# A change to a kernel

A Trainium2 kernel in raw Bass. Each change is traced through the code before it is run; then its result is given, and at the end why.

## The inputs

The reference program's inputs, by name, type and shape:

~~~text
x: float32 [4, 512, 512]
ctx_1024: float32 [4, 512, 256]
fside_BxSx2_0: float32 [4, 512, 2]
L0_attn_Wq: float32 [512, 512]
L0_attn_Wk: float32 [512, 512]
L0_attn_Wv: float32 [512, 512]
L0_attn_Wbeta: float32 [16, 512]
L0_attn_Wg1: float32 [32, 512]
L0_attn_Wg2: float32 [512, 32]
L0_attn_g_norm: float32 [512]
L0_attn_Wo: float32 [512, 512]
L0_xattn_in_proj_w: float32 [512, 256]
L0_xattn_conv_w: float32 [512, 1, 4]
L0_xattn_conv_b: float32 [512]
L0_xattn_x_proj_w: float32 [48, 512]
L0_xattn_dt_proj_w: float32 [512, 16]
L0_xattn_dt_proj_b: float32 [512]
L0_xattn_A_log: float32 [512, 16]
L0_xattn_D: float32 [512]
L0_ffn_up_weight: float32 [2048, 512]
L0_ffn_down_weight: float32 [512, 2048]
L0_ffn_up_scale: float32 [2048]
L0_ffn_down_scale: float32 [512]
L0_ffn_output_scale: float32 [1]
L1_attn_w_qkv: float32 [512, 1536]
L1_attn_b_qkv: float32 [1536]
L1_attn_pool_q: float32 [4, 512]
L1_attn_w_lm_qkv: float32 [512, 1536]
L1_attn_b_lm_qkv: float32 [1536]
L1_attn_w_lm_out: float32 [512, 512]
L1_attn_b_lm_out: float32 [512]
L1_attn_w_l2t_q: float32 [512, 512]
L1_attn_b_l2t_q: float32 [512]
L1_attn_w_l2t_out: float32 [512, 512]
L1_attn_b_l2t_out: float32 [512]
L1_attn_w_lm_kv: float32 [512, 1024]
L1_attn_b_lm_kv: float32 [1024]
L1_attn_w_out: float32 [512, 512]
L1_attn_b_out: float32 [512]
L1_attn_w_gate: float32 [512, 32]
L1_attn_b_gate: float32 [32]
L1_xattn_Wq: float32 [512, 512]
L1_xattn_Wkv: float32 [256, 1024]
L1_xattn_Wout: float32 [512, 512]
L1_xattn_bout: float32 [512]
L1_ffn_w1: float32 [1408, 512]
L1_ffn_w2: float32 [1408, 512]
L1_ffn_w3: float32 [512, 1408]
~~~

## The kernel

This version passes the check below. Parts that the changes do not touch are left out, as marked.

~~~python
from contextlib import ExitStack
import numpy as np
import concourse.bass as bass
from concourse import mybir
F32 = mybir.dt.float32
BF16 = mybir.dt.bfloat16
ALU = mybir.AluOpType
ACT = mybir.ActivationFunctionType
AX = mybir.AxisListType
P = 128
B, L, D = 4, 512, 512
T = L // P
C = D // P
BANK = 512
LN_EPS = 1e-5
class Signals:
    SHARED = ("x", "tokens", "x_read", "residual", "pool_step", "stored", "normed", "var", "std", "stats", "aggregated", "dve_step", "act_step", "filled",
              "emptied_by_act", "emptied_by_dve", "weights", "late")
    def __init__(self, nc, ctx, stages, per):
        self.nc, self.ctx, self.stages, self.per = nc, ctx, stages, per
# ... lines 21 to 26 left out
    def __getitem__(self, name):
        sem = self.bases.get(name, (name, 0))[0]
        if sem not in self.sems:
            self.sems[sem] = self.ctx.enter_context(self.nc.semaphore(sem))
# ... lines 31 to 34 left out
class Engine:
    def __init__(self, e, name, signals):
        self.e, self.name, self.s, self.b = e, name, signals, 0
    def at(self, name, k=None):
        per = self.s.per.get(name, 1)
        k = per if k is None else k
        return self.s[name], self.b * per + (self.s.base(name) + k)
    def at_all(self, name):
        return self.s[name], self.s.base(name) + self.s.per.get(name, 1)
    def at_last_turn(self, name):
        return self.at(name, 0)
    def up(self, name, by=1):
        sem = self.s[name]
        self.s.risen[name] += by
        return sem, by
    def up_step(self, stage):
        return self.up(f"{stage}_{self.name}_step")
    def at_step(self, stage):
        name = f"{stage}_{self.name}_step"
        return self.at(name, self.s.risen[name])
class Ring:
    def __init__(self, stage, ps, first, count, plan, width=1):
        self.stage, self.ps, self.first, self.count, self.width = stage, ps, first, count, width
        self.index, self.by, per = {}, [], {}
        for i, (name, eng) in enumerate(plan):
            per[eng] = per.get(eng, 0) + 1
            self.index[name] = i
            self.by.append((eng, per[eng]))
        self.per = per
    def bank(self, name):
        at = self.first + self.index[name] % self.count * self.width
        return self.ps[:, at, :] if self.width == 1 else self.ps[:, at:at + self.width, :]
    def at_free(self, pe, name):
        i = self.index[name]
        if i >= self.count:
            eng, k = self.by[i - self.count]
        else:
            last = max(j for j in range(len(self.by)) if j % self.count == i)
            eng, k = self.by[last][0], 0
        return pe.at(f"{self.stage}_emptied_by_{eng}", k)
    def at_filled(self, eng, name):
        return eng.at(f"{self.stage}_filled", self.index[name] + 1)
    def at_emptied(self, eng, name):
        by, k = self.by[self.index[name]]
        return eng.at(f"{self.stage}_emptied_by_{by}", k)
    def at_all_emptied(self, pe):
        return [pe.at(f"{self.stage}_emptied_by_{eng}", k) for eng, k in self.per.items()]
    def fill(self, pe, name):
        rise = pe.up(f"{self.stage}_filled")
        assert pe.s.risen[f"{self.stage}_filled"] == self.index[name] + 1, name
        return rise
    def empty(self, eng, name):
        rise = eng.up(f"{self.stage}_emptied_by_{eng.name}")
        assert (eng.name, eng.s.risen[f"{self.stage}_emptied_by_{eng.name}"]) == self.by[self.index[name]], name
        return rise
class Arena:
    def __init__(self, tensor, start=0):
        self.t, self.at = tensor, start
    def __call__(self, *shape, dt=F32):
        n = int(np.prod(shape))
# ... lines 95 to 97 left out
        assert self.at <= self.t.shape[1], self.at
        if dt != F32:
            v = v.bitcast(dt)
        if len(shape) > 1:
            names = "abcdef"[:len(shape)]
            v = v.rearrange(f"p ({' '.join(names)}) -> p {' '.join(names)}",
                            **{n: s for n, s in zip(names[1:], shape[1:])})
        return v
def spread(ap, axis, n):
    a = ap.unsqueeze(axis)
    shape = list(a.shape)
    shape[axis] = n
    return a.broadcast_to(shape)
def load_weight(eng, name, dst, src):
    eng.e.dma_start(dst, src.rearrange("(c p) n -> p c n", p=P)).then_inc(*eng.up(name, 16))
# ... lines 113 to 116 left out
        ps = ring.bank(("xT", t))
# ... lines 118 to 120 left out
def act_copy_tiles(act, ring, name, dst):
    for t in range(T):
        act.e.wait_ge(*ring.at_filled(act, (name, t)))
        ps = ring.bank((name, t))
        act.e.activation(
            dst[:, :, t * P:(t + 1) * P], ps.rearrange("p (c n) -> p c n", c=C), ACT.Copy).then_inc(*ring.empty(act, (name, t)))
def pe_project(pe, ring, name, lhsT, rhs, chunks, n=BANK, first=None):
    pe.e.wait_ge(*ring.at_free(pe, name))
    ps = ring.bank(name)
    m = lhsT(0).shape[-1]
    for k in range(chunks):
        ins = pe.e.matmul(ps[:m, :n], lhsT(k), rhs(k), start=(k == 0), stop=(k == chunks - 1))
        if k == 0 and first:
            ins.then_inc(*pe.up(first))
    ins.then_inc(*ring.fill(pe, name))
def pe_narrow(pe, ring, name, xT, w, n):
    pe.e.wait_ge(*ring.at_free(pe, name))
    ps = ring.bank(name)
# ... lines 139 to 173 left out
def sp_load_x(sp, stage, x, src):
    sp.e.wait_ge(*sp.at_last_turn(f"{stage}_stored"))
    sp.e.wait_ge(*sp.at_all(f"{stage}_weights"))
    sp.e.dma_start(x, src[sp.b].rearrange("(t p) d -> p t d", p=P)).then_inc(*sp.up(f"{stage}_x", 16))
def pool_load_x(pool, stage, x, src):
    pool.e.wait_ge(*pool.at_last_turn(f"{stage}_x_read"))
    pool.e.dma_start(x, src[pool.b].rearrange("(t p) d -> p t d", p=P)).then_inc(*pool.up(f"{stage}_tokens", 16))
def sp_load_residual(sp, stage, xr, src):
    sp.e.wait_ge(*sp.at_last_turn(f"{stage}_stored"))
# ... lines 183 to 200 left out
class Delta(Stage):
# ... lines 202 to 206 left out
    def __init__(self, io, carve, ps, x_in, x_out):
# ... lines 208 to 219 left out
        s.K = carve(T, D)
# ... lines 221 to 223 left out
        s.R = carve(T, 2, D)
# ... lines 225 to 230 left out
        s.A = carve(T, s.G, P)
# ... lines 232 to 247 left out
        plan = [(("xT", t), "act") for t in range(T)]
# ... lines 249 to 336 left out
    def pe_turn(self, pe):
        s, e, R = self, pe.e, self.ring
# ... lines 339 to 341 left out
        for t in range(T):
            pe_project(pe, R, ("k", t), lambda k: s.xT[:, k, tile(t)], lambda k: s.wk[:, k, :], C,
                       first=None if t else "delta_x_read")
        for c in range(C):
            pe_project(pe, R, ("q", c), lambda k: s.wq[:, k, tile(c)], lambda k: s.xT[:, k, :], C)
        pe.e.wait_ge(*R.at_free(pe, "beta"))
        ps = R.bank("beta")
# ... lines 349 to 353 left out
        pe_project(pe, R, "g1", lambda k: s.wg1[:, k, :], lambda k: s.xT[:, k, :], C)
        pe.e.wait_ge(*pe.at("delta_k_unit"))
        for t in range(T):
            pe.e.wait_ge(*R.at_free(pe, ("kT", t)))
            ps = R.bank(("kT", t))
            for c in range(C):
                ins = e.transpose(ps[:, tile(c)], s.K[:, t, tile(c)], s.ident)
# ... lines 361 to 373 left out
        for t in range(T):
            pe_project(pe, R, ("v", t), lambda k: s.xT[:, k, tile(t)], lambda k: s.wv[:, k, :], C)
        pe.e.wait_ge(*R.at_emptied(pe, "g1"))
        for t in range(T):
            pe_project(pe, R, ("g2", t), lambda k: s.g1[:s.HD, tile(t)], lambda k: s.wg2[:s.HD, :], 1)
        for c in range(C):
# ... lines 380 to 417 left out
            for name, t0 in (("mn", 0), ("mn2", 2)):
                for h in range(2):
# ... lines 420 to 422 left out
                    for t in range(2):
                        k = s.K[rows, t0 + t, tile(c)]
# ... lines 425 to 473 left out
        for t in range(T):
            pe_project(pe, R, ("y", t), lambda k: s.xT[:, k, tile(t)], lambda k: s.wo[:, k, :], C)
    def act_turn(self, act):
        s, e, R = self, act.e, self.ring
        act_copy_tiles(act, R, "xT", s.xT)
        for t in range(T):
            act.e.wait_ge(*R.at_filled(act, ("k", t)))
            ps = R.bank(("k", t))
            e.activation(s.K[:, t, :], ps, ACT.Silu).then_inc(*R.empty(act, ("k", t)))
# ... lines 483 to 489 left out
        ps = R.bank("beta")
        e.activation(s.beta.rearrange("p t h -> p (t h)"), ps[:, :T * s.H], ACT.Sigmoid).then_inc(*R.empty(act, "beta"))
        act.e.wait_ge(*R.at_filled(act, "g1"))
        ps = R.bank("g1")
        e.activation(s.g1[:s.HD, :], ps[:s.HD, :], ACT.Copy).then_inc(*R.empty(act, "g1"))
# ... lines 495 to 507 left out
        for c in range(C):
            for t in range(T):
                act.e.wait_ge(*R.at_filled(act, ("nt", c, t)))
                ps = R.bank(("nt", c, t))
                e.activation(s.NT[:, t, :, :], ps.rearrange(
                    "p (g n) -> p g n", g=s.G), ACT.Copy).then_inc(*R.empty(act, ("nt", c, t)))
# ... lines 514 to 517 left out
            e.activation(s.WT, ps, ACT.Copy).then_inc(*R.empty(act, ("wT", c)))
# ... lines 519 to 529 left out
    def dve_turn(self, dve):
        s, e, R = self, dve.e, self.ring
        st = "delta"
        heads = lambda v: v.rearrange("p t (h d) -> p t h d", d=s.HD)
        dve.e.wait_ge(*R.at_emptied(dve, ("k", T - 1)))
        e.tensor_tensor(s.sq, s.K, s.K, ALU.mult).then_inc(*dve.up_step(st))
# ... lines 536 to 542 left out
        for t in range(T):
            e.tensor_tensor(heads(s.K)[:, t], heads(s.K)[:, t], spread(s.ss[:, t, :], 2, s.HD),
# ... lines 545 to 549 left out
        for t in range(T):
            e.tensor_tensor(s.R[:, t, 1, :].rearrange("p (h d) -> p h d", d=s.HD), heads(s.K)[:, t],
# ... lines 552 to 566 left out
            gram(0, i)
        dve.e.wait_ge(*dve.at_last_turn("delta_stored"))
        for t in range(T):
            dve.e.wait_ge(*R.at_filled(dve, ("v", t)))
            ps = R.bank(("v", t))
            ins = e.tensor_tensor(s.R[:, t, 0, :].rearrange("p (h d) -> p h d", d=s.HD),
                                  ps.rearrange("p (h d) -> p h d", d=s.HD),
                                  spread(s.beta[:, t, :], 2, s.HD), ALU.mult)
            ins.then_inc(*R.empty(dve, ("v", t)))
        for c in range(C):
            for t in range(T):
                dve.e.wait_ge(*R.at_filled(dve, ("y0", c, t)))
                ps = R.bank(("y0", c, t))
                e.tensor_copy(
                    s.Y0[:, t], ps[:, :2 * P].rearrange("p (u n) -> p u n", u=2)).then_inc(*R.empty(dve, ("y0", c, t)))
            dve.e.wait_ge(*R.at_emptied(dve, ("y0", c, T - 1)))
            for m in range(3):
                if m == 2 and c + 1 < C:
                    for t in range(T):
                        gram(c + 1, t)
                for t in range(T):
                    dve.e.wait_ge(*R.at_filled(dve, ("it", c, m, t)))
                    ps = R.bank(("it", c, m, t))
                    e.tensor_tensor(
                        s.X[:, t], s.Y0[:, t], ps[:, :2 * P].rearrange("p (u n) -> p u n", u=2), ALU.subtract).then_inc(*R.empty(dve, ("it", c, m, t)))
            for name, t0 in (("mn", 0), ("mn2", 2)):
                for h in range(2):
                    dve.e.wait_ge(*R.at_filled(dve, (name, c, h)))
                    ps = R.bank((name, c, h))
                    e.tensor_tensor(
                        s.MN[:, h, t0:t0 + 2].rearrange("p t u n -> p (t u) n"),
                        ps.rearrange("p (a n) -> p a n", n=P), spread(s.bm, 1, 4), ALU.mult).then_inc(*R.empty(dve, (name, c, h)))
            if c:
                dve.e.wait_ge(*R.at_filled(dve, ("o", c - 1, T - 1)))
            e.memset(s.S[:, 0, :], 0.0).then_inc(*dve.up("delta_s0"))
            dve.e.wait_ge(*dve.at("delta_s0", c + 1))
            dve.e.wait_ge(*R.at_emptied(dve, ("mn2", c, 1)))
            for i in range(7):
                if i:
                    dve.e.wait_ge(*R.at_emptied(dve, ("st", c, i - 1)))
                e.tensor_tensor(s.Sn, s.S[:, i, :], s.MN[:, i % 2, i // 2, 1, :], ALU.add).then_inc(*dve.up_step(st))
                dve.e.wait_ge(*dve.at_step(st))
                dve.e.wait_ge(*R.at_filled(dve, ("st", c, i)))
                ps = R.bank(("st", c, i))
                e.tensor_tensor(s.S[:, i + 1, :], s.Sn, ps[:, :P], ALU.subtract).then_inc(*R.empty(dve, ("st", c, i)))
                if c + 1 < C and i < T:
                    gram(c + 1, T + i)
            for t in range(T):
                dve.e.wait_ge(*R.at_filled(dve, ("dl", c, t)))
                ps = R.bank(("dl", c, t))
                e.tensor_tensor(s.dl[:, t, :], s.X[:, t, 0, :], ps[:, :P], ALU.subtract).then_inc(*R.empty(dve, ("dl", c, t)))
            if c == 0:
                dve.e.wait_ge(*R.at_emptied(dve, ("g2", T - 1)))
            for t in range(T):
                dve.e.wait_ge(*R.at_filled(dve, ("o", c, t)))
                ps = R.bank(("o", c, t))
                e.tensor_tensor(
                    s.og[:, t, c * P:(c + 1) * P], ps[:, :P], s.gate[:, t, c * P:(c + 1) * P], ALU.mult).then_inc(*R.empty(dve, ("o", c, t)))
            dve.e.wait_ge(*R.at_emptied(dve, ("o", c, T - 1)))
            og, sq = s.og[:, :, c * P:(c + 1) * P], s.Y0[:, :, 0, :]
            e.tensor_tensor(sq, og, og, ALU.mult).then_inc(*dve.up_step(st))
            dve.e.wait_ge(*dve.at_step(st))
            e.tensor_reduce(s.ss[:, :, c * s.G:(c + 1) * s.G], heads(sq), AX.X, ALU.add).then_inc(*dve.up_step(st))
            dve.e.wait_ge(*dve.at_step(st))
        e.tensor_scalar(s.ss, s.ss, 1.0 / s.HD, 1e-6, ALU.mult, ALU.add).then_inc(*dve.up("delta_og_squares"))
        dve.e.wait_ge(*dve.at("delta_og_root"))
        e.reciprocal(s.ss, s.ss).then_inc(*dve.up_step(st))
        dve.e.wait_ge(*dve.at_step(st))
        for t in range(T):
            e.tensor_tensor(heads(s.og)[:, t], heads(s.og)[:, t], spread(s.ss[:, t, :], 2, s.HD),
                                     ALU.mult).then_inc(*dve.up("delta_og"))
        dve.e.wait_ge(*dve.at("delta_residual"))
        for t in range(T):
            dve.e.wait_ge(*R.at_filled(dve, ("y", t)))
            ps = R.bank(("y", t))
            e.tensor_tensor(s.r[:, t, :], s.xr[:, t, :], ps, ALU.add).then_inc(*R.empty(dve, ("y", t)))
            dve.e.wait_ge(*R.at_emptied(dve, ("y", t)))
            s.norm.dve_tile(dve, s.r, t)
        s.norm.dve_finish(dve, s.r, s.r)
class Scan(Stage):
# ... lines 647 to 652 stand in the diff
        s.io, s.x_in, s.x_out, s.ps = io, x_in, x_out, ps
        s.wi, s.wx, s.wbc, s.wdt = carve(s.CC, D), carve(C, s.R), carve(C, 2 * s.N), carve(D)
        s.cw, s.cb, s.dtb, s.A, s.Dp = carve(C, s.K), carve(C), carve(C), carve(C, s.N), carve(C)
        s.sel = carve(2 * s.N, P, dt=BF16)
        s.ident = carve(P)
        s.x = carve(T, D)
        s.ctx = carve(s.CC, L)
        s.pad = s.K - 1
        s.up = carve(C, s.pad + L)
        s.u = carve(C, L)
        s.xd = carve(L)
        s.bc, s.bm, s.br = carve(L, dt=BF16), carve(L, dt=BF16), carve(2, L)
        s.dt = carve(C, L)
        s.dtu = carve(C, L)
        s.dA = carve(2, C, L)
        s.dBu = carve(2, C, L)
        s.h = carve(s.HS, C, L)
        s.hC = carve(s.HS, C, L)
        s.Bb, s.Cb = carve(s.ROWS, L), carve(s.ROWS, L)
        s.norm = Norm("scan", carve)
        s.v, s.e, s.w, s.lw = s.dBu[:, 0], s.dBu[:, 1], s.h[:, 0], s.h[:, 1]
# ... lines 674 to 680 stand in the diff
        s.ring = Ring("scan", ps, 0, 4, plan)
    def sp_before(self, sp):
        s, io, w = self, self.io, "scan_weights"
        load_weight(sp, w, s.wi, io["B_inT"])
        load_weight(sp, w, s.wx, io["B_xT"][:, :s.R])
        load_weight(sp, w, s.wbc, io["B_xT"][:, s.R:])
        sp.e.wait_ge(*sp.at_all("scan_wdt_zero"))
        sp.e.dma_start(s.wdt[:s.R, :], io["B_dtT"]).then_inc(*sp.up(w, 16))
        for dst, src in ((s.cw, "B_conv"), (s.cb, "B_convb"), (s.dtb, "B_dtb"), (s.A, "B_Alog"), (s.Dp, "B_D")):
            sp.e.dma_start(dst, io[src]).then_inc(*sp.up(w, 16))
        sp.e.dma_start(s.staged[:6 * s.N], io["c_select"]).then_inc(*sp.up("scan_select", 16))
        sp.e.dma_start(s.ident, io["c_masks"][:, 0, :]).then_inc(*sp.up(w, 16))
    def pe_before(self, pe):
        pe.e.wait_ge(*pe.at_all("scan_weights"))
        pe.e.wait_ge(*pe.at_all("scan_selectors"))
    def pool_before(self, pool):
        pool.e.memset(self.up[:, :, 0:self.pad], 0.0).then_inc(*pool.up("scan_zeros"))
        pool.e.memset(self.dA[:, :, :, 0:1], 0.0).then_inc(*pool.up("scan_zeros"))
        pool.e.memset(self.wdt, 0.0).then_inc(*pool.up("scan_wdt_zero"))
        pool.e.memset(self.xd, 0.0).then_inc(*pool.up("scan_zeros"))
        pool.e.wait_ge(*pool.at_all("scan_weights"))
    def act_before(self, act):
        act.e.wait_ge(*act.at_all("scan_weights"))
        act.e.wait_ge(*act.at_all("scan_zeros"))
        act.e.activation(self.A, self.A, ACT.Exp).then_inc(*act.up("scan_exp_a"))
    def dve_before(self, dve):
        dve.e.wait_ge(*dve.at_all("scan_weights"))
        dve.e.wait_ge(*dve.at_all("scan_zeros"))
        dve.e.wait_ge(*dve.at_all("scan_exp_a"))
        dve.e.tensor_scalar(self.A, self.A, -1.0, None, ALU.mult).then_inc(*dve.up("scan_a"))
        dve.e.wait_ge(*dve.at_all("scan_select"))
        dve.e.tensor_copy(self.sel[:6 * self.N].rearrange("p i n -> p (i n)"), self.staged[:6 * self.N]).then_inc(*dve.up("scan_selectors"))
        dve.e.wait_ge(*dve.at_all("scan_selectors"))
    def sp_turn(self, sp):
        s = self
        sp.e.wait_ge(*sp.at_last_turn("scan_normed"))
        sp.e.wait_ge(*sp.at_all("scan_weights"))
        sp.e.dma_start(s.x, s.x_in[sp.b].rearrange("(t p) d -> p t d", p=P)).then_inc(*sp.up("scan_x", 16))
        sp_store_x(sp, "scan", s.x_out, s.y)
    def pe_turn(self, pe):
# ... lines 721 to 735 stand in the diff
            pe_project(pe, R, ("dt", c), lambda k: s.wdt[:, tile(c)], lambda k: s.xd, 1)
        pe.e.wait_ge(*pe.at("scan_parts"))
        m = 6 * s.N
        def rows(n):
            for name, i in (("B", n), ("C", s.N + n)):
                pe_project(pe, R, (name, n), lambda k: s.sel[:m, i, :], lambda k: s.bc[:m, :], 1)
        rows(0)
        rows(1)
        rows(2)
        for n in range(s.N):
            if n + 3 < s.N:
                rows(n + 3)
            if n < s.N - 1:
                pe.e.wait_ge(*pe.at("scan_hC", n + 1))
            else:
                pe.e.wait_ge(*pe.at("scan_hC_last"))
            for c in range(C):
                ins = e.matmul(s.ps[:, 4 + c, :], s.ident, s.hC[:, n % s.HS, c, :], start=(n == 0), stop=(n == s.N - 1))
            ins.then_inc(*pe.up("scan_summed"))
        for t in range(T):
            pe.e.wait_ge(*R.at_free(pe, ("yT", t)))
        for c in range(C):
            pe.e.wait_ge(*pe.at("scan_yz", c + 1))
            for t in range(T):
                ins = e.transpose(R.bank(("yT", t))[:, tile(c)], s.yz[:, c, tile(t)], s.ident)
                if c == C - 1:
# ... lines 762 to 773 stand in the diff
        e.activation(s.xd[:s.R, :], ps[:s.R, :], ACT.Copy).then_inc(*R.empty(act, "xd"))
        for c in range(C):
            act.e.wait_ge(*R.at_emptied(act, ("dt", c)))
            e.activation(s.e[:, c], s.v[:, c], ACT.Abs).then_inc(*act.up("scan_abs"))
        for c in range(C):
            act.e.wait_ge(*act.at("scan_abs", c + 1))
            e.activation(s.e[:, c], s.e[:, c], ACT.Exp, scale=-1.0).then_inc(*act.up("scan_exp"))
        for c in range(C):
            act.e.wait_ge(*act.at("scan_one_plus", c + 1))
            e.activation(s.lw[:, c], s.w[:, c], ACT.Ln).then_inc(*act.up("scan_ln"))
        act.e.wait_ge(*act.at_all("scan_a"))
        def rows(n):
            if n >= s.ROWS:
                act.e.wait_ge(*act.at("scan_driven", n - s.ROWS + 1))
            act.e.wait_ge(*R.at_filled(act, ("B", n)))
            e.activation(s.Bb[:, n % s.ROWS, :], R.bank(("B", n)), ACT.Copy).then_inc(*R.empty(act, ("B", n)))
            if n >= s.ROWS:
                act.e.wait_ge(*act.at("scan_hC", n - s.ROWS + 1))
            act.e.wait_ge(*R.at_filled(act, ("C", n)))
            e.activation(s.Cb[:, n % s.ROWS, :], R.bank(("C", n)), ACT.Copy).then_inc(*R.empty(act, ("C", n)))
        rows(0)
        rows(1)
        for n in range(s.N):
            if n >= 2:
                act.e.wait_ge(*act.at("scan_scanned", n - 1))
            for c in range(C):
                if n == 0:
                    act.e.wait_ge(*act.at("scan_dt", c + 1))
                e.activation(s.dA[:, n % 2, c, 1:], s.dt[:, c, 1:], ACT.Exp,
                                      scale=s.A[:, c, n:n + 1]).then_inc(*act.up("scan_decay"))
            if n + 2 < s.N:
                rows(n + 2)
# ... lines 806 to 815 stand in the diff
            if n >= s.HS:
                pool.e.wait_ge(*pool.at("scan_summed", n - s.HS + 1))
# ... lines 818 to 834 stand in the diff
        e.tensor_copy(s.bc[:m], ps[:m]).then_inc(*dve.up_step(st))
        dve.e.wait_ge(*dve.at_step(st))
        e.tensor_tensor(s.br[:m, 0], ps[:m], s.bc[:m], ALU.subtract).then_inc(*R.empty(dve, "bc"))
        dve.e.wait_ge(*R.at_emptied(dve, "bc"))
        e.tensor_copy(s.bm[:m], s.br[:m, 0]).then_inc(*dve.up_step(st))
        dve.e.wait_ge(*dve.at_step(st))
        e.tensor_tensor(s.br[:m, 1], s.br[:m, 0], s.bm[:m], ALU.subtract).then_inc(*dve.up_step(st))
        dve.e.wait_ge(*dve.at_step(st))
        e.tensor_copy(s.bc[m:2 * m], s.bm[:m]).then_inc(*dve.up("scan_parts"))
        e.tensor_copy(s.bc[2 * m:3 * m], s.br[:m, 1]).then_inc(*dve.up("scan_parts"))
        for c in range(C):
            dve.e.wait_ge(*R.at_filled(dve, ("dt", c)))
            ps = R.bank(("dt", c))
            e.tensor_scalar(s.v[:, c, :], ps, s.dtb[:, c:c + 1], None, ALU.add).then_inc(*R.empty(dve, ("dt", c)))
        for c in range(C):
            dve.e.wait_ge(*dve.at("scan_exp", c + 1))
            e.tensor_scalar(s.w[:, c], s.e[:, c], 1.0, None, ALU.add).then_inc(*dve.up("scan_one_plus"))
        for c in range(C):
            dve.e.wait_ge(*dve.at("scan_one_plus", c + 1))
            e.scalar_tensor_tensor(s.e[:, c], s.w[:, c], 1.0, s.e[:, c], ALU.subtract, ALU.subtract).then_inc(*dve.up_step(st))
            dve.e.wait_ge(*dve.at_step(st))
            e.scalar_tensor_tensor(s.v[:, c], s.v[:, c], 0.0, s.e[:, c], ALU.max, ALU.subtract).then_inc(*dve.up_step(st))
        dve.e.wait_ge(*dve.at_step(st))
        for c in range(C):
            dve.e.wait_ge(*dve.at("scan_ln", c + 1))
            e.scalar_tensor_tensor(s.lw[:, c], s.w[:, c], 1.0, s.lw[:, c], ALU.is_gt, ALU.mult).then_inc(*dve.up_step(st))
            dve.e.wait_ge(*dve.at_step(st))
            e.tensor_tensor(s.dt[:, c], s.v[:, c], s.lw[:, c], ALU.add).then_inc(*dve.up("scan_dt"))
        dve.e.wait_ge(*dve.at("scan_dt"))
        e.tensor_tensor(s.dtu, s.dt, s.u, ALU.mult).then_inc(*dve.up_step(st))
        dve.e.wait_ge(*dve.at_step(st))
        def drive(n):
            dve.e.wait_ge(*R.at_emptied(dve, ("B", n)))
            e.tensor_tensor(s.dBu[:, n % 2], s.dtu, spread(s.Bb[:, n % s.ROWS, :], 1, C), ALU.mult).then_inc(*dve.up("scan_driven"))
        flat = lambda v: v.rearrange("p c l -> p (c l)")
        drive(0)
        for n in range(s.N):
            if n + 1 < s.N:
                if n:
                    dve.e.wait_ge(*dve.at("scan_scanned", n))
                drive(n + 1)
            dve.e.wait_ge(*dve.at("scan_decay", C * (n + 1)))
            dve.e.wait_ge(*dve.at("scan_driven", n + 1))
            if n >= s.HS:
                dve.e.wait_ge(*dve.at("scan_hC", n - s.HS + 1))
            e.tensor_tensor_scan(flat(s.h[:, n % s.HS]), flat(s.dA[:, n % 2]), flat(s.dBu[:, n % 2]),
                                          0.0, ALU.mult, ALU.add).then_inc(*dve.up("scan_scanned"))
        n = s.N - 1
        dve.e.wait_ge(*dve.at("scan_scanned"))
        dve.e.wait_ge(*dve.at("scan_summed", n - s.HS + 1))
        dve.e.wait_ge(*R.at_emptied(dve, ("C", n)))
        e.tensor_tensor(s.hC[:, n % s.HS], s.h[:, n % s.HS], spread(s.Cb[:, n % s.ROWS, :], 1, C), ALU.mult).then_inc(*dve.up("scan_hC_last"))
        dve.e.wait_ge(*dve.at("scan_summed"))
        dve.e.wait_ge(*dve.at("scan_gate"))
        for c in range(C):
            e.scalar_tensor_tensor(s.yz[:, c, :], s.u[:, c, :], s.Dp[:, c:c + 1], s.ps[:, 4 + c, :],
                                                ALU.mult, ALU.add).then_inc(*dve.up_step(st))
            dve.e.wait_ge(*dve.at_step(st))
            e.tensor_tensor(s.yz[:, c], s.yz[:, c], s.sz[:, c], ALU.mult).then_inc(*dve.up("scan_yz"))
        for t in range(T):
            dve.e.wait_ge(*R.at_filled(dve, ("yT", t)))
            ps = R.bank(("yT", t))
            e.tensor_tensor(s.r[:, t, :], s.x[:, t, :], ps, ALU.add).then_inc(*R.empty(dve, ("yT", t)))
            dve.e.wait_ge(*R.at_emptied(dve, ("yT", t)))
            s.norm.dve_tile(dve, s.r, t)
        dve.e.wait_ge(*dve.at_last_turn("scan_stored"))
        s.norm.dve_finish(dve, s.r, s.y)
def dve_split3(dve, stage, x, rest, parts):
    e = dve.e
    e.tensor_copy(parts[0], x).then_inc(*dve.up_step(stage))
    dve.e.wait_ge(*dve.at_step(stage))
    e.tensor_tensor(rest, x, parts[0], ALU.subtract).then_inc(*dve.up_step(stage))
    dve.e.wait_ge(*dve.at_step(stage))
    e.tensor_copy(parts[1], rest).then_inc(*dve.up_step(stage))
    dve.e.wait_ge(*dve.at_step(stage))
    return e.tensor_tensor(parts[2], rest, parts[1], ALU.subtract)
class SignFFN(Stage):
    name, pool_works = "sign", True
    F = 2048
    FC = F // P
# ... lines 915 to 918 left out
        s.up = carve(C, s.F, dt=BF16)
# ... lines 920 to 933 left out
        plan = [(("xT", t), "act") for t in range(T)] + [(("up", m), "act") for m in range(s.FC)]
# ... lines 935 to 971 left out
        s, e, R = self, pe.e, self.ring
# ... lines 973 to 997 left out
        s, e, R = self, act.e, self.ring
# ... lines 999 to 1006 left out
    def dve_turn(self, dve):
        s, e, R = self, dve.e, self.ring
# ... lines 1009 to 1016 left out
        dve.e.wait_ge(*dve.at_last_turn("sign_stored"))
# ... lines 1018 to 1026 left out
class Landmark(Stage):
# ... lines 1028 to 1078 left out
        plan = [(("xT", t), "act") for t in range(T)]
# ... lines 1080 to 1095 left out
        n, step = len(self.items), 0
# ... lines 1097 to 1160 left out
    def pool_turn(self, pool):
        s, e = self, pool.e
        pool_load_x(pool, "landmark", s.x, s.x_in)
        for i, (c, t) in enumerate(s.items):
# ... lines 1165 to 1175 left out
    def pe_small(self, pe, name, w, col0, src):
        s, e, R = self, pe.e, self.ring
        pe.e.wait_ge(*R.at_free(pe, (name, "rows")))
        ps = R.bank((name, "rows"))
# ... lines 1180 to 1186 left out
        e.transpose(R.bank(name)[:, :P], s.rows[:, s.SMALL.index(name) % 2, :], s.ident).then_inc(*R.fill(pe, name))
    def pe_pool_turn(self, pe, w):
        s, e, R = self, pe.e, self.ring
        pe.e.wait_ge(*pe.at(f"landmark_{w}_weights"))
        pe.e.wait_ge(*R.at_free(pe, (w, "T")))
        ps = R.bank((w, "T"))
# ... lines 1193 to 1196 left out
        s, e, R = self, pe.e, self.ring
# ... lines 1198 to 1209 left out
    def pe_landmarks(self, pe, step):
        s, e, R = self, pe.e, self.ring
# ... lines 1212 to 1230 left out
        elif step == "lv":
            pe.e.wait_ge(*pe.at("landmark_lm4", 1))
            pe_project(pe, R, "lv", rep, lambda k: s.wlm[:, k, 2 * D:], C)
# ... lines 1234 to 1290 left out
        else:
# ... lines 1292 to 1294 left out
            pe_project(pe, R, "gv", rep, lambda k: s.wkv[:, k, D:], C)
    def pe_turn(self, pe):
        s, e, R = self, pe.e, self.ring
# ... lines 1298 to 1301 left out
        for t in range(T):
# ... lines 1303 to 1306 left out
            pe_project(pe, R, ("v", t), lambda k: s.xT[:, k, tile(t)], lambda k: s.wqkv[:, k, 2 * D:], C)
        def turn(t):
            for i, name in enumerate(("qT", "kT")):
# ... lines 1310 to 1315 left out
        for t in range(T):
            for i, name in enumerate("qk"):
                pe_project(pe, R, (name, t), lambda k: s.xT[:, k, tile(t)],
# ... lines 1319 to 1388 left out
        for t in range(T):
            pe_project(pe, R, ("y", t), lambda k: s.xT[:, k, tile(t)], lambda k: s.wo[:, k, :], C)
    def act_turn(self, act):
        s, e, R = self, act.e, self.ring
        tile = lambda t: slice(t * P, (t + 1) * P)
        chunks = lambda ps: ps.rearrange("p (c n) -> p c n", c=C)
# ... lines 1395 to 1397 left out
        for t in range(T):
            if t == 0:
                act.e.wait_ge(*act.at_last_turn("landmark_stored"))
            for name, dst in (("qT", s.QT), ("kT", s.KT)):
                act.e.wait_ge(*R.at_filled(act, (name, t)))
                ps = R.bank((name, t))
                e.activation(dst[:, :, tile(t)], chunks(ps), ACT.Copy).then_inc(*R.empty(act, (name, t)))
# ... lines 1405 to 1407 left out
        def pool_copy(w):
            act.e.wait_ge(*R.at_filled(act, (w, "T")))
            e.activation(s.cT.rearrange("p a n -> p (a n)"), R.bank((w, "T")), ACT.Copy).then_inc(*R.empty(act, (w, "T")))
        def landmarks(step):
# ... lines 1412 to 1418 left out
            elif step == "lpT":
                act.e.wait_ge(*R.at_filled(act, "lpT"))
                e.activation(s.cT.rearrange("p a n -> p (a n)")[:, :8 * s.NL],
                             R.bank("lpT")[:, :8 * s.NL], ACT.Copy).then_inc(*R.empty(act, "lpT"))
            elif step == "loT":
                act.e.wait_ge(*R.at_filled(act, "loT"))
                e.activation(s.sm, R.bank("loT")[:, :C * s.NL].rearrange("p (c n) -> p c n", c=C),
                             ACT.Copy).then_inc(*R.empty(act, "loT"))
        pairs = lambda v: v.rearrange("p (g h k) -> p h g k", g=4, h=2)
        for what, i in s.local_order():
# ... lines 1429 to 1439 left out
            elif what == "t":
                act.e.wait_ge(*R.at_filled(act, ("t", i)))
                ps = R.bank(("t", i))
                e.activation(s.pT[:, i % 2].rearrange("p a n -> p (a n)"), ps, ACT.Copy).then_inc(*R.empty(act, ("t", i)))
            else:
                act.e.wait_ge(*R.at_filled(act, ("o", i)))
                ps = R.bank(("o", i))
                e.activation(s.lout[:, t, tile(c)], ps[:, :P], ACT.Copy).then_inc(*R.empty(act, ("o", i)))
        for what, i in s.global_order():
# ... lines 1449 to 1454 left out
            elif what == "gt":
# ... lines 1456 to 1459 left out
                e.activation(s.pT[:, i % 2].rearrange("p a n -> p (a n)"), ps, ACT.Copy).then_inc(*R.empty(act, ("gt", i)))
# ... lines 1461 to 1463 left out
        e, st = dve.e, "landmark"
# ... lines 1465 to 1473 left out
        s, e, R, st = self, dve.e, self.ring, "landmark"
        blocks = lambda v: v.rearrange("p (h n) -> p h n", h=s.NB)
        dve.e.wait_ge(*R.at_filled(dve, (w, "s")))
        ps = R.bank((w, "s"))
        ins = s.dve_shift(dve, s.cs[:, 0, :], ps, None, s.cmx[:, :s.NB], s.NB, s.S)
# ... lines 1479 to 1487 left out
        s, e, R, st = self, dve.e, self.ring, "landmark"
# ... lines 1489 to 1503 left out
        s, e, R, st = self, dve.e, self.ring, "landmark"
        s.dve_rows(dve, k_name)
        dve.e.wait_ge(*R.at_filled(dve, k_name))
        ps = R.bank(k_name)[:, :C * s.NL].rearrange("p (c n) -> p c n", c=C)
# ... lines 1508 to 1517 left out
        s, e, R = self, dve.e, self.ring
        dve.e.wait_ge(*R.at_filled(dve, v_name))
        ps = R.bank(v_name)
# ... lines 1521 to 1524 left out
    def dve_rows(self, dve, name):
        s, R = self, self.ring
        dve.e.wait_ge(*R.at_filled(dve, (name, "rows")))
        dve.e.tensor_copy(s.rows[:, s.SMALL.index(name) % 2, :], R.bank((name, "rows"))[:, :P]).then_inc(*R.empty(dve, (name, "rows")))
# ... lines 1529 to 1531 left out
    def dve_turn(self, dve):
        s, e, R, st = self, dve.e, self.ring, "landmark"
# ... lines 1534 to 1536 left out
        dve.e.wait_ge(*dve.at_last_turn("landmark_normed"))
# ... lines 1538 to 1547 left out
        for t in range(T):
            for i, name in enumerate("qk"):
# ... lines 1550 to 1719 left out
class Cross(Stage):
    name, pool_works = "cross", True
    H, DH = 32, 16
    CC = 2
# ... lines 1724 to 1730 left out
    def __init__(self, io, carve, ps, x_in, x_out):
        s = self
        s.io, s.x_in, s.x_out = io, x_in, x_out
        s.wq, s.wkv, s.wo, s.bo = carve(C, D), carve(s.CC, 2 * D), carve(C, D), carve(D)
        s.ident, s.identb, s.freq = carve(P), carve(P, dt=BF16), carve(8)
        s.x, s.xr, s.xT, s.ctx = carve(T, D), carve(T, D), carve(C, L), carve(s.CC, L)
        s.pos, s.ang = carve(T, 2), carve(2, T, 8)
        s.rope = carve(T, 6, 8)
        s.at, s.tmp, s.rest = carve(T, D), carve(D), carve(D)
# ... lines 1740 to 1752 left out
        plan = [(("xT", t), "act") for t in range(T)]
        plan += [(("v", t), "act") for t in range(T)]
        items = [(w, t) for t in range(T) for w in "kq"]
        for i, it in enumerate(items + [None]):
# ... lines 1757 to 1825 left out
    def pool_turn(self, pool):
        s, e = self, pool.e
        pool_load_x(pool, "cross", s.x, s.x_in)
        e.dma_start(s.ctx, s.io["B_ctxT"][pool.b].rearrange("(c p) l -> p c l", p=P)).then_inc(*pool.up("cross_ctx", 16))
        e.dma_start(s.pos, s.io["E_pos"][pool.b].rearrange("(t p) a -> p t a", p=P)).then_inc(*pool.up("cross_pos", 16))
        for i, (w, t) in enumerate(s.items):
# ... lines 1832 to 1835 left out
            e.tensor_copy(s.stack[:, i % 2, :, again(0)[0], :], s.stack[:, i % 2, :, order.index(0), :]).then_inc(*pool.up("cross_stacked"))
            pool.e.wait_ge(*pool.at("cross_parts", i + 1))
            e.tensor_tensor(s.carrier[:, 1 + 2 * T + i:2 + 2 * T + i], s.carrier[:, 0:1], s.carrier[:, 0:1], ALU.add)
            e.tensor_copy(s.stack[:, i % 2, :, again(1)[0], :], s.stack[:, i % 2, :, order.index(1), :]).then_inc(*pool.up("cross_stacked"))
    def pe_turn(self, pe):
        s, e, R = self, pe.e, self.ring
        tile = lambda t: slice(t * P, (t + 1) * P)
        pe.e.wait_ge(*pe.at_last_turn("cross_end_emptied_by_act"))
        pe_transpose_x(pe, R, s.x, s.ident, "cross_tokens")
        pe.e.wait_ge(*pe.at_last_turn("cross_end_emptied_by_dve"))
        pe.e.wait_ge(*pe.at("cross_ctx"))
        for t in range(T):
            pe_project(pe, R, ("v", t), lambda k: s.ctx[:, k, tile(t)], lambda k: s.wkv[:, k, D:], s.CC)
        pe.e.wait_ge(*R.at_emptied(pe, ("xT", T - 1)))
        for i, it in enumerate(s.items + [None]):
            if it:
                w, t = it
                src, wt, n = (s.xT, s.wq, C) if w == "q" else (s.ctx, s.wkv, s.CC)
                pe_project(pe, R, it, lambda k: src[:, k, tile(t)], lambda k: wt[:, k, :D], n,
# ... lines 1855 to 1867 left out
        for at in R.at_all_emptied(pe):
# ... lines 1869 to 1913 left out
        for at in s.rexp.at_all_emptied(pe):
            pe.e.wait_ge(*at)
        for at in s.rout.at_all_emptied(pe):
            pe.e.wait_ge(*at)
        for at in s.rturn.at_all_emptied(pe):
# ... lines 1919 to 1927 left out
        for t in range(T):
            pe_project(pe, s.rend, ("y", t), lambda k: s.xT[:, k, tile(t)], lambda k: s.wo[:, k, :], C)
    def act_turn(self, act):
        s, e, R = self, act.e, self.ring
# ... lines 1932 to 1934 left out
        for t in range(T):
            act.e.wait_ge(*R.at_filled(act, ("v", t)))
            ps = R.bank(("v", t))
            e.activation(s.V[:, t, :, 0:16], ps.rearrange("p (h d) -> p h d", h=s.H), ACT.Copy).then_inc(*R.empty(act, ("v", t)))
        act.e.wait_ge(*act.at("cross_angles"))
        e.activation(s.ang, s.ang, ACT.Sin).then_inc(*act.up("cross_sines"))
        for i, it in enumerate(s.items + [None]):
            if it:
# ... lines 1943 to 1945 left out
                e.activation(s.raw[:, i % 2], R.bank(it), ACT.Copy).then_inc(*R.empty(act, it))
            if i:
                w, t = s.items[i - 1]
                for j in range(4):
# ... lines 1950 to 1952 left out
                    e.activation(dst, ps.rearrange("p (h n) -> p h n", h=8), ACT.Copy).then_inc(*R.empty(act, (w + "T", t, j)))
            if it:
# ... lines 1955 to 1957 left out
                e.activation(s.stack[:, i % 2, :, last, :], s.stack[:, i % 2, :, order.index(0), :], ACT.Copy).then_inc(*act.up("cross_hi_again"))
        act.e.wait_ge(*act.at_last_turn("cross_stored"))
        for what, i in s.order():
            if what == "mT":
# ... lines 1962 to 1965 left out
                e.activation(s.mT[:3 * s.HB, i % 2], ps, ACT.Copy).then_inc(*s.rturn.empty(act, ("mT", i)))
# ... lines 1967 to 1975 left out
        for t in range(T):
            act.e.wait_ge(*s.rend.at_filled(act, ("aT", t)))
            ps = s.rend.bank(("aT", t))
            e.activation(s.xT[:, :, tile(t)], ps.rearrange("p (c n) -> p c n", c=C), ACT.Copy).then_inc(*s.rend.empty(act, ("aT", t)))
        s.norm.act_sqrt(act)
    def dve_turn(self, dve):
        s, e, R, st = self, dve.e, self.ring, "cross"
        dve.e.wait_ge(*dve.at("cross_pos"))
        at = lambda i: s.ang[:, i].rearrange("p t (a f) -> p t a f", a=2)
# ... lines 1985 to 1989 left out
        for i, (src, by) in enumerate(((0, .25), (1, -.25), (1, .25), (0, 1.), (1, -1.), (1, 1.))):
# ... lines 1991 to 1994 left out
        for i, (w, t) in enumerate(s.items):
# ... lines 1996 to 2012 left out
            hi, mid, lo = (stack[:, :, order.index(a), :] for a in range(3))
# ... lines 2014 to 2062 left out
class Ternary(Stage):
# ... lines 2064 to 2069 left out
        s.io, s.x_in, s.x_out, s.ps = io, x_in, x_out, ps
# ... lines 2071 to 2088 left out
        plan = [(("xT", t), "act") for t in range(T)]
# ... lines 2090 to 2095 left out
    def sp_before(self, sp):
        s, io = self, self.io
        sp.e.dma_start(s.ident, io["c_masks"][:, 0, :]).then_inc(*sp.up("ternary_weights", 16))
        for i, n in enumerate(("F_w1T", "F_w2T", "F_w3T")):
# ... lines 2100 to 2109 left out
    def act_before(self, act):
        s = self
        for i in range(3):
            act.e.wait_ge(*act.at_all(f"ternary_rounded{i}"))
            act.e.activation(s.w[i].rearrange("p c n -> p (c n)"), s.staged[:, i, :], ACT.Copy,
# ... lines 2115 to 2144 left out
    def pool_turn(self, pool):
        pool.e.wait_ge(*pool.at_last_turn("ternary_xq"))
        pool.e.dma_start(self.x, self.x_in[pool.b].rearrange("(t p) d -> p t d", p=P)).then_inc(*pool.up("ternary_tokens", 16))
    def pe_turn(self, pe):
        s, e, R = self, pe.e, self.ring
# ... lines 2150 to 2157 left out
        for t in range(T):
            pe.e.wait_ge(*R.at_emptied(pe, ("xT", t)))
            for i, (at, n) in enumerate(s.PARTS):
                for name, w in (("g", s.w[0]), ("u", s.w[1])):
                    pe_project(pe, R, (name, t, i), lambda k: s.xqT[:, k, tile(t)], lambda k: w[:, k, at:at + n], C, n)
        for t in range(T):
# ... lines 2164 to 2171 left out
            pe_project(pe, R, ("y", t), lambda k: s.hqT[:, t % 2, k, :], lambda k: s.w[2][:, k, :], s.FC)
    def act_turn(self, act):
        s, e, R = self, act.e, self.ring
        for t in range(T):
            act.e.wait_ge(*R.at_filled(act, ("xT", t)))
            ps = R.bank(("xT", t)).bitcast(BF16)
            e.activation(s.xqT[:, :, t * P:(t + 1) * P],
                                                   ps[:, :D].rearrange("p (c n) -> p c n", c=C), ACT.Copy).then_inc(*R.empty(act, ("xT", t)))
        act.e.wait_ge(*act.at("ternary_x_scales"))
        for t in range(T):
            for i, (at, n) in enumerate(s.PARTS):
# ... lines 2183 to 2189 left out
        for t in range(T):
            if t >= 2:
                act.e.wait_ge(*R.at_filled(act, ("y", t - 2)))
            for i in range(2):
# ... lines 2194 to 2196 left out
                e.activation(
                    s.hqT[:, t % 2, lo:hi, :], ps[:, :(hi - lo) * P].rearrange("p (c n) -> p c n", n=P), ACT.Copy).then_inc(*R.empty(act, ("hT", t, i)))
# ... lines 2199 to 2206 left out
    def xr_of(self, src):
        return self.xr[:, 0, :] if src.shape[-1] == D else src
    def dve_turn(self, dve):
        s, e, R, st = self, dve.e, self.ring, "ternary"
# ... lines 2211 to 2226 left out
        for t in range(T):
            for i, (at, n) in enumerate(s.PARTS):
# ... lines 2229 to 2248 left out
        dve.e.wait_ge(*dve.at_last_turn("ternary_stored"))
# ... lines 2250 to 2258 left out
def build(nc, io, per):
    with ExitStack() as ctx:
        arena = ctx.enter_context(nc.sbuf_tensor("arena", [P, 53000], F32))
        ps = ctx.enter_context(nc.psum_tensor("ps", [P, 8, BANK], F32))
        signals = Signals(nc, ctx, [cls.name for cls in STAGES], per)
        xs = [io["x"]] + [io[f"d_x{i}"] for i in range(len(STAGES) - 1)] + [io["out"]]
        stages = [cls(io, Arena(arena), ps, xs[i], xs[i + 1]) for i, cls in enumerate(STAGES)]
        block = ctx.enter_context(nc.Block())
        def memory_free(eng, i):
            if i:
                name = f"{stages[i - 1].name}_stored"
                eng.e.wait_ge(signals[name], signals.base(name) + B * per.get(name, 1))
            eng.b = 0
        @block.sync
        def _(e):
            sp = Engine(e, "sp", signals)
            for i, stage in enumerate(stages):
# ... lines 2276 to 2281 left out
        def _(e):
            pool = Engine(e, "pool", signals)
            for i, stage in enumerate(stages):
# ... lines 2285 to 2290 left out
        def _(e):
            act = Engine(e, "act", signals)
            for i, stage in enumerate(stages):
# ... lines 2294 to 2298 left out
        def _(e):
            dve = Engine(e, "dve", signals)
            for i, stage in enumerate(stages):
# ... lines 2302 to 2306 left out
        def _(e):
            pe = Engine(e, "pe", signals)
            for i, stage in enumerate(stages):
# ... lines 2310 to 2346 left out
def layouts(i):
    chunks = lambda v: np.ascontiguousarray(v.reshape(-1, P).T)
# ... lines 2349 to 2352 left out
    d["A_gn"] = chunks(i["L0_attn_g_norm"])
# ... lines 2354 to 2358 left out
    d["B_convb"], d["B_dtb"], d["B_D"] = (chunks(i["L0_xattn_" + n]) for n in ("conv_b", "dt_proj_b", "D"))
    d["C_upT"], d["C_downT"] = t(i["L0_ffn_up_weight"]), t(i["L0_ffn_down_weight"])
    d["C_us"], d["C_ds"], d["C_os"] = chunks(i["L0_ffn_up_scale"]), i["L0_ffn_down_scale"], i["L0_ffn_output_scale"]
# ... lines 2362 to 2366 left out
    d["D_blq"], d["D_blk"] = chunks(d["D_blm"][:D]), chunks(d["D_blm"][D:2 * D])
    d["D_blo"], d["D_bl2q"] = chunks(i["L1_attn_b_lm_out"]), chunks(i["L1_attn_b_l2t_q"])
    d["D_bl2o"], d["D_bgk"] = chunks(i["L1_attn_b_l2t_out"]), chunks(d["D_bkv"][:D])
# ... lines 2370 to 2373 left out
def program(nc, arrays, per):
    io = {n: nc.dram_tensor("in_" + n, a.shape, mybir.dt.from_np(a.dtype), kind="ExternalInput").ap()
# ... lines 2376 to 2390 left out
~~~

## The check

Each version is built for the chip and then run in the instruction-level simulator with its race detector on. The run must end, and the outputs must be finite and agree with the reference within bounds. A version can fail by a data race, a semaphore race, a deadlock, NaN or inf, wrong values, a read of memory that it has not written, or a refusal by the build. The simulator fills memory that was never written with NaN and refuses most reads of bytes that still belong to an earlier tile.

## Change 1, to the kernel above

~~~diff
--- before.py
+++ after.py
@@ -647,6 +647,7 @@
     name, pool_works = "scan", True
     N, R, K = 16, 16, 4
     CC = 2
+    POOL_CONV, DVE_CONV, ORDER = (0,), (1, 2, 3), (0, 1, 2, 3)
     ROWS, HS = 4, 3
     def __init__(self, io, carve, ps, x_in, x_out):
         s = self
@@ -674,7 +675,7 @@
         s.staged = s.dBu.rearrange("p a c l -> p (a c l)")[:, :2 * s.N * P]
         s.sz = carve(C, L)
         s.yz, s.r, s.y = s.h[:, 0], s.h[:, 1], carve(C, L)
-        plan = [(("u", c), "act") for c in range(C)] + [("xd", "act"), ("bc", "dve")] + [(("dt", c), "dve") for c in range(C)]
+        plan = [("xd", "act"), ("bc", "dve")] + [(("dt", c), "dve") for c in range(C)]
         for n in range(s.N):
             plan += [(("B", n), "act"), (("C", n), "act")]
         plan += [(("yT", t), "dve") for t in range(T)]
@@ -721,15 +722,18 @@
         s, e, R = self, pe.e, self.ring
         pe.e.wait_ge(*pe.at("scan_ctx"))
         tile = lambda t: slice(t * P, (t + 1) * P)
-        for c in range(C):
-            pe_project(pe, R, ("u", c), lambda k: s.wi[:, k, tile(c)], lambda k: s.ctx[:, k, :], s.CC)
+        pe.e.wait_ge(*pe.at_last_turn("scan_yz"))
+        for c in self.ORDER:
+            for k in range(s.CC):
+                ins = e.matmul(s.ps[:, 4 + c, :], s.wi[:, k, tile(c)], s.ctx[:, k, :], start=(k == 0), stop=(k == s.CC - 1))
+            ins.then_inc(*pe.up("scan_entered"))
         pe.e.wait_ge(*R.at_free(pe, "xd"))
         pe.e.wait_ge(*R.at_free(pe, "bc"))
-        for c in range(C):
-            pe.e.wait_ge(*pe.at("scan_u", c + 1))
+        for i, c in enumerate(self.ORDER):
+            pe.e.wait_ge(*pe.at("scan_u", i + 1))
             for name, w in (("xd", s.wx), ("bc", s.wbc)):
-                ins = e.matmul(R.bank(name)[:w.shape[-1]], w[:, c, :], s.u[:, c, :], start=(c == 0), stop=(c == C - 1))
-                if c == C - 1:
+                ins = e.matmul(R.bank(name)[:w.shape[-1]], w[:, c, :], s.u[:, c, :], start=(i == 0), stop=(i == C - 1))
+                if i == C - 1:
                     ins.then_inc(*R.fill(pe, name))
         pe.e.wait_ge(*R.at_emptied(pe, "xd"))
         for c in range(C):
@@ -762,12 +766,14 @@
                     ins.then_inc(*R.fill(pe, ("yT", t)))
     def act_turn(self, act):
         s, e, R = self, act.e, self.ring
-        for c in range(C):
-            act.e.wait_ge(*R.at_filled(act, ("u", c)))
-            ps = R.bank(("u", c))
-            e.activation(s.up[:, c, s.pad:], ps, ACT.Copy).then_inc(*R.empty(act, ("u", c)))
-        for c in range(C):
-            act.e.wait_ge(*act.at("scan_conv", c + 1))
+        for i, c in enumerate(s.ORDER):
+            act.e.wait_ge(*act.at("scan_entered", i + 1))
+            e.activation(s.up[:, c, s.pad:], s.ps[:, 4 + c, :], ACT.Copy).then_inc(*act.up("scan_up"))
+        for c in s.ORDER:
+            if c in s.POOL_CONV:
+                act.e.wait_ge(*act.at("scan_pool_conv", s.POOL_CONV.index(c) + 1))
+            else:
+                act.e.wait_ge(*act.at("scan_conv", s.DVE_CONV.index(c) + 1))
             e.activation(s.u[:, c, :], s.dt[:, c, :], ACT.Silu, bias=s.cb[:, c:c + 1]).then_inc(*act.up("scan_u"))
         act.e.wait_ge(*R.at_filled(act, "xd"))
         ps = R.bank("xd")
@@ -806,10 +812,24 @@
         act.e.wait_ge(*act.at("scan_x"))
         e.activation(s.sz, s.x, ACT.Silu).then_inc(*act.up("scan_gate"))
         s.norm.act_sqrt(act)
+    def convolve(self, eng, chunks, done, step):
+        s, e = self, eng.e
+        for c in chunks:
+            eng.e.wait_ge(*eng.at("scan_up", s.ORDER.index(c) + 1))
+            e.tensor_scalar(s.dt[:, c, :], s.up[:, c, 0:L], s.cw[:, c, 0:1], None, ALU.mult).then_inc(*eng.up(step))
+            eng.e.wait_ge(*eng.at(step))
+            for k in range(1, s.K):
+                ins = e.scalar_tensor_tensor(s.dt[:, c, :], s.up[:, c, k:k + L], s.cw[:, c, k:k + 1],
+                                             s.dt[:, c, :], ALU.mult, ALU.add)
+                if k < s.K - 1:
+                    ins.then_inc(*eng.up(step))
+                    eng.e.wait_ge(*eng.at(step))
+            ins.then_inc(*eng.up(done))
     def pool_turn(self, pool):
         s, e, R = self, pool.e, self.ring
-        pool.e.wait_ge(*pool.at_last_turn("scan_filled"))
+        pool.e.wait_ge(*pool.at_last_turn("scan_entered"))
         e.dma_start(s.ctx, s.io["B_ctxT"][pool.b].rearrange("(c p) l -> p c l", p=P)).then_inc(*pool.up("scan_ctx", 16))
+        s.convolve(pool, s.POOL_CONV, "scan_pool_conv", "scan_pool_step")
         for n in range(s.N - 1):
             pool.e.wait_ge(*R.at_emptied(pool, ("C", n)))
             pool.e.wait_ge(*pool.at("scan_scanned", n + 1))
@@ -818,17 +838,7 @@
             e.tensor_tensor(s.hC[:, n % s.HS], s.h[:, n % s.HS], spread(s.Cb[:, n % s.ROWS, :], 1, C), ALU.mult).then_inc(*pool.up("scan_hC"))
     def dve_turn(self, dve):
         s, e, R, st = self, dve.e, self.ring, "scan"
-        for c in range(C):
-            dve.e.wait_ge(*R.at_emptied(dve, ("u", c)))
-            e.tensor_scalar(s.dt[:, c, :], s.up[:, c, 0:L], s.cw[:, c, 0:1], None, ALU.mult).then_inc(*dve.up_step(st))
-            dve.e.wait_ge(*dve.at_step(st))
-            for k in range(1, s.K):
-                ins = e.scalar_tensor_tensor(s.dt[:, c, :], s.up[:, c, k:k + L], s.cw[:, c, k:k + 1],
-                                             s.dt[:, c, :], ALU.mult, ALU.add)
-                if k < s.K - 1:
-                    ins.then_inc(*dve.up_step(st))
-                    dve.e.wait_ge(*dve.at_step(st))
-            ins.then_inc(*dve.up("scan_conv"))
+        s.convolve(dve, s.DVE_CONV, "scan_conv", "scan_dve_step")
         m = 2 * s.N
         dve.e.wait_ge(*R.at_filled(dve, "bc"))
         ps = R.bank("bc")
~~~

### Trace

1. The diff, hunk by hunk.
   - Class constants: `POOL_CONV = (0,)`, `DVE_CONV = (1, 2, 3)`, `ORDER = (0, 1, 2, 3)`.
   - `plan` loses its four `("u", c)` entries, so ring indices shift by 4 over PSUM banks 0 to 3.
   - `pe_turn`: the input projection now writes banks 4 to 7, behind `at_last_turn("scan_yz")`, raising `scan_entered`. The `xd`/`bc` accumulation follows `ORDER`.
   - `act_turn`: copies banks 4 to 7 into `s.up`, raising `scan_up`. Silu waits on `scan_pool_conv` or `scan_conv`.
   - New `convolve(eng, chunks, done, step)`, with `eng.up(step)` and `eng.at(step)`.
   - `pool_turn`: the ctx gate becomes `scan_entered`, and a convolution of chunk 0 is added.
   - `dve_turn`: the inline convolution becomes `s.convolve(dve, s.DVE_CONV, "scan_conv", "scan_dve_step")`.

2. Ring. Before, "xd" had index 4 and bank 4 % 4 = 0; now it has index 0 and bank 0. "bc" stays on bank 1, `("dt", 0)` on bank 2. Removing exactly `count` = 4 entries leaves every later bank the same. In `at_free`, "xd" now has i = 0 < 4, so it waits for the previous turn's last user of bank 0. The plan has 2 + 4 + 32 + 4 = 42 entries, so the last j with j % 4 == 0 is 40, which is `("yT", 2)`, emptied by dve. `k = 0` asks for the whole of the previous turn, and `self.b * per` covers that.

3. Does the projection overwrite banks 4 to 7 while the last turn still reads them? The last readers are DVE's `scalar_tensor_tensor(s.yz[:, c, :], ..., s.ps[:, 4 + c, :], ...)`, each followed by a step wait and then an instruction raising `scan_yz`. PE waits `at_last_turn("scan_yz")`, which is `b * 4` plus the base. At b = 0 that is met at the stage start; at b = 1 it needs all four. These reads come before the new writes.
   Later in the turn the hC sums restart the same banks with `start=(n == 0)`. They wait on `scan_hC`, which hangs on a scan, hence on `scan_dt` and the convolution, hence on ACT's copies out of those banks (`scan_up`). That order is transitive through waits.

4. ACT. `scan_entered` rises once per chunk after the k = 1 matmul; the Trainium skill on the tensor engine says matmuls complete in program order, so the increment covers both matmuls of the chunk. `ORDER` is the identity, so the i-th rise belongs to chunk i. Silu for c = 0 waits `scan_pool_conv` 1; for c = 1, 2, 3 it waits `scan_conv` 1, 2, 3. These match `DVE_CONV.index(c) + 1`.

5. The ctx reload: `at_last_turn("scan_entered")` requires every projection of the previous turn, and only those matmuls read `s.ctx` in the printed PE lines. The lhsT shape is 128 by 128 and the output 512 fp32, one bank. Nothing is left open there.

6. The helper's waits. The deleted code had `.then_inc(*dve.up_step(st))` with `dve.e.wait_ge(*dve.at_step(st))`. `at_step` is `return self.at(name, self.s.risen[name])`, the number of rises issued so far in the turn. (`Ring.fill` asserts `risen` equals index + 1, so it counts the rises of one turn.) The new code has
   `e.tensor_scalar(...).then_inc(*eng.up(step))` and `eng.e.wait_ge(*eng.at(step))`.
   `at` with no k runs `k = per if k is None else k` where `per = self.s.per.get(name, 1)`. Which value does it wait for?

7. What `per` holds. The lines filling it are left out, but its meaning shows in use. `dve.at("scan_dt")` stands after four rises of `scan_dt` and before `s.dtu` reads all of `s.dt`. `pe.at("scan_parts")` stands for two rises. `b * per` is also the turn offset, which works only if `per` is the number of rises in one turn. So `at(name)` asks for the last rise of the current turn.

8. Pool, turn 0, by hand. Rises of `scan_pool_step` per turn: one for `tensor_scalar`, then for k = 1, 2 (`k < s.K - 1` with K = 4) one each; k = 3 raises `scan_pool_conv`. One chunk gives per = 3, and no other printed line raises this name.
   - `tensor_scalar` completes: base + 1.
   - `wait_ge(scan_pool_step, base + 0 * 3 + 3)`: needs base + 3.
   - The second and third rises belong to Pool instructions that stand after this wait in Pool's own queue.
   Could something else lift the semaphore? "pool_step" is in `SHARED`, so stages appear to share it with offsets through `base`; but memory is handed over stage by stage, and Pool itself is the raiser of this stage's name and is blocked. The wait is never met.

9. DVE, turn 0. The same helper gets `step = "scan_dve_step"`. The convolution contributes 3 chunks × 3 = 9 rises, and later `up_step(st)` calls in `dve_turn` add more (bc split, softplus, yz and others). So per is well above 9. The first wait after `tensor_scalar` on chunk 1 asks for the whole turn's count with only one rise done. The rest are raised by DVE instructions behind that wait. DVE blocks on its own.

10. Could a fallback of 1 rescue it? `per.get(name, 1)` gives 1 if the name is absent. Then `at("scan_dt")` would also mean one rise, contradicting step 7, and the second turn's offsets would collapse. A first counting pass with empty `per` could build that way, but the checked program needs true counts.

11. Consequences. ACT's first Silu waits `scan_pool_conv` 1, never raised; PE waits `scan_u` 1; SP's store waits for the result. All engines stop in the first turn of the Scan stage.

12. Remaining places. Pool's operands in `convolve` (`s.dt`, `s.up`, `s.cw`) are all SBUF, so the rule that GpSimd cannot touch PSUM is kept. The skill does not list `scalar_tensor_tensor` for or against GpSimd, so a refusal is possible but unsupported. `s.up`'s pad columns are zeroed in `pool_before`, and `act_before` waits `scan_zeros` before any `scan_up` rises, so Pool's read is covered. `s.dt` is rewritten only after `scan_up`, which follows last turn's `scan_yz`, after the decays that read it.

13. Weighing. The buffer moves hold up. The self-wait in `convolve` is met on every schedule, on both Pool and DVE, at the first tap of the first turn. The forecast is a deadlock, with a small remainder for an instruction refusal at build.

Verdict before the run: it deadlocks (chance of passing: 3 in 100).

### Result

The version was refused by the build.

~~~text
ValueError: I-975: Engine Pool is invalid for TensorScalarPtr instruction. Must be DVE. A scalar_tensor_tensor runs only on the Vector engine (DVE), and the compiler refuses the program. Use nc.vector.scalar_tensor_tensor
  line 2291, in build: @block.gpsimd
  line 2299, in _: stage.pool_turn(pool)
  line 832, in pool_turn: s.convolve(pool, s.POOL_CONV, "scan_pool_conv", "scan_pool_step")
  line 822, in convolve: ins = e.scalar_tensor_tensor(s.dt[:, c, :], s.up[:, c, k:k + L], s.cw[:, c, k:k + 1],
~~~

## Trying a fix

The build refuses `scalar_tensor_tensor` on Pool with I-975: the instruction runs only on DVE. The stack goes from `pool_turn` at line 832 to line 822 in `convolve`. The change set it off by handing Pool chunk 0 of a body that only DVE ran before; Pool's `tensor_scalar`, two lines earlier, was accepted. A repair that keeps chunk 0 on Pool needs a Pool form of the taps: a product in scratch, then a `tensor_tensor` add. `s.hC[:, 1, 0, :]` is SBUF and idle then. Behind the refusal stands the fault of steps 6 to 9: `eng.at(step)` asks for the whole turn's rises, at both printed waits in `convolve`, on Pool and DVE. They need `eng.s.risen[step]`, as in `at_step`. Mending the helper keeps the split of chunks.

~~~diff
--- before.py
+++ after.py
@@ -818,11 +818,17 @@
             eng.e.wait_ge(*eng.at("scan_up", s.ORDER.index(c) + 1))
             e.tensor_scalar(s.dt[:, c, :], s.up[:, c, 0:L], s.cw[:, c, 0:1], None, ALU.mult).then_inc(*eng.up(step))
-            eng.e.wait_ge(*eng.at(step))
+            eng.e.wait_ge(*eng.at(step, eng.s.risen[step]))
             for k in range(1, s.K):
-                ins = e.scalar_tensor_tensor(s.dt[:, c, :], s.up[:, c, k:k + L], s.cw[:, c, k:k + 1],
-                                             s.dt[:, c, :], ALU.mult, ALU.add)
+                if eng.name == "pool":
+                    tap = s.hC[:, 1, 0, :]
+                    e.tensor_scalar(tap, s.up[:, c, k:k + L], s.cw[:, c, k:k + 1], None, ALU.mult).then_inc(*eng.up(step))
+                    eng.e.wait_ge(*eng.at(step, eng.s.risen[step]))
+                    ins = e.tensor_tensor(s.dt[:, c, :], s.dt[:, c, :], tap, ALU.add)
+                else:
+                    ins = e.scalar_tensor_tensor(s.dt[:, c, :], s.up[:, c, k:k + L], s.cw[:, c, k:k + 1],
+                                                 s.dt[:, c, :], ALU.mult, ALU.add)
                 if k < s.K - 1:
                     ins.then_inc(*eng.up(step))
-                    eng.e.wait_ge(*eng.at(step))
+                    eng.e.wait_ge(*eng.at(step, eng.s.risen[step]))
             ins.then_inc(*eng.up(done))
     def pool_turn(self, pool):
~~~

Pool now issues only forms that it was seen to accept, and each self-wait asks for a rise already issued; Pool makes 6 step rises a turn. The scratch is written after `scan_up`, which follows the last turn's sums through `scan_yz`, and `scan_pool_conv` leads to the scans before slot 1 of `hC` is refilled. Risks are the left-out bookkeeping of shared semaphores, the semaphore total with three new names, and a later refusal of a Pool instruction. These weigh moderately. Chance of passing: 82 in 100.

The patched version passed the check.

The run confirms that the build takes Pool's new taps and that the whole passes; nothing was run on a chip. The patch cures the refusal and keeps chunk 0 on Pool. One scratch row serves all the taps, so each product after the first waits for the add before it. The `risen[step]` waits were not run alone, so the hang is unproven. Pool's `tensor_scalar` stands not "two lines earlier" but three, at 819. No other printed place needs mending.

## Why change 1 failed

The rule that decides the case comes from the message: `scalar_tensor_tensor` runs only on DVE. Before the change the same statement stood in `dve_turn`, and that engine made it legal. The build raises while it is still emitting Pool's instructions, so no wait was ever executed.

A second rule follows from the order of an engine's own queue, though no run tested it alone: a wait of an engine on its own step signal may ask only for rises issued before it. That is what `at_step` did in the deleted code.

On a chip. The build refuses this version, so no program exists and nothing reaches a chip.

The trace in hindsight. Step 12 reached the place and left it: "a refusal is possible but unsupported". It checked that Pool's operands were in SBUF, but did not look at which engine issues the instruction in the printed code. Every other `scalar_tensor_tensor` printed is issued by DVE, while the printed Pool compute is `memset`, `tensor_copy` and `tensor_tensor`. The helper was the first printed code to hand the instruction to Pool. That is a hint and not proof: the helper's `tensor_scalar`, which no printed Pool code had used either, was not the line refused.

Step 13 ranked the deadlock far above a refusal. Waits are met only when a program runs; a refusal at build comes before them. So step 11 is false too: it says that all engines stop in the first turn of the Scan stage, but no engine started.

The self-wait of steps 6 to 10 was never run. The lines that fill `per` are left out; if it holds the rises of one turn, as the printed uses suggest, `at` asks for the turn's full count, 3 on Pool for one chunk, after one rise, so a hang is likely had the build passed. The patched version does not have it: it passes `eng.s.risen[step]` to `at`. The ring count of 42 entries and the moves to banks 4 to 7 hold up.

To carry over. When a change moves work from DVE to Pool through a shared helper, check each instruction of the helper for legality on Pool before tracing waits: `scalar_tensor_tensor` is DVE only, and a build refusal comes before any deadlock.
